# A change to a kernel

A Trainium2 kernel in raw Bass. Each change is traced through the code before it is run; then its result is given, and at the end why.

## The inputs

From the reference program:

~~~python
kernel_name = 'mk_adaln_ffn_d2_seqx_r8_23f270'
~~~

The reference program's inputs, by name, type and shape:

~~~text
x: float32 [2, 512, 128]
cond_1024: float32 [2, 128]
mask_Bx1x1xS_ff0: float32 [2, 1, 1, 512]
L0_cond_c_attn_w: float32 [128, 384]
L0_cond_c_attn_b: float32 [384]
L0_cond_c_proj_w: float32 [128, 128]
L0_cond_c_proj_b: float32 [128]
L0_cond_uk_w: float32 [128, 128]
L0_cond_uk_b: float32 [128]
L0_cond_uv_w: float32 [128, 128]
L0_cond_uv_b: float32 [128]
L0_ffn_expert_tokens: float32 [8, 128]
L0_ffn_W1: float32 [8, 128, 512]
L0_ffn_b1: float32 [8, 512]
L0_ffn_W2: float32 [8, 512, 512]
L0_ffn_b2: float32 [8, 512]
L0_ffn_W3: float32 [8, 512, 128]
L0_ffn_b3: float32 [8, 128]
L1_cond_weight: float32 [1, 128, 128, 1]
L1_ffn_gate_w: float32 [128, 8]
L1_ffn_c_fc: float32 [8, 128, 512]
L1_ffn_fc_bias: float32 [8, 1, 512]
L1_ffn_c_proj: float32 [8, 512, 128]
L1_ffn_proj_bias: float32 [8, 1, 128]
~~~

## The kernel

This version passes the check below. Parts that the changes do not touch are left out, as marked.

~~~python
from contextlib import ExitStack
import concourse.bass as bass
from concourse import mybir
ALU = mybir.AluOpType
ACT = mybir.ActivationFunctionType
F32 = mybir.dt.float32
BF16 = mybir.dt.bfloat16
F16 = mybir.dt.float16
I32 = mybir.dt.int32
U32 = mybir.dt.uint32
AX_X = mybir.AxisListType.X
P = 128
B, S, D = 2, 512, 128
R = S // P
H, HD = 16, 8
# ... lines 16 to 18 left out
E = 8
HID = 512
HC = HID // P
SM_SCALE = float(HD) ** -0.5
MASKED = -30000.0
Q_PART = (0, 0, 1, 1, 0, 2)
K_PART = (0, 1, 0, 1, 2, 0)
# ... lines 26 to 29 left out
IMG = 32
SLOTS0 = B * S
NB = (2 * B * S + E * (P - 1)) // P
# ... lines 33 to 38 stand in the diff
PRODUCTS = ((0, 0), (0, 1), (1, 0))
W_TILES = HC * HC + 2 * HC
W_EARLY = HC * HC + HC
W_RING = 4
LEAD, UNROLL = 3, 4
LOOPS = (NB - LEAD - 4) // UNROLL
REST = LEAD + LOOPS * UNROLL
DUMP1 = E * CAP
ROW_B1, ROW_B2, ROW_FC, ROW_QKV, ROW_PROJ, ROW_UK, ROW_UV, ROW_ET, ROW_IMG = (
    0, E * HC, 2 * E * HC, 3 * E * HC, 3 * E * HC + 3, 3 * E * HC + 4, 3 * E * HC + 5,
    3 * E * HC + 6, 3 * E * HC + 6 + E)
N_ROWS = ROW_IMG + B
# ... lines 51 to 56 left out
UNITS = score_units()
# ... lines 58 to 61 left out
def build(nc, x, cond, mask, attn_w, attn_b, proj_w, proj_b, uk_w, uk_b, uv_w, uv_b,
          et, W1, b1, W2, b2, W3, b3, l1w, gate_w, c_fc, fc_b, c_proj, pr_b, out):
    ctx = ExitStack()
    with ctx:
        def dram(name, shape, dt):
            return nc.dram_tensor(name, shape, dt).ap()
        def sem(name):
# ... lines 69 to 78 stand in the diff
        zeros = w2_sb[HC - 1][0]
# ... lines 80 to 87 stand in the diff
        tri = sb("tri", [P, P], BF16)
        onesb = sb("onesb", [P, P], BF16)
        cols = sb("cols", [P, N_ROWS])
        projb_bc = sb("projb_bc", [P, D])
        gate_sb = sb("gate_sb", [P, E])
        wc_sb = sb("wc_sb", [P, B, P])
        wcT_sb = sb("wcT_sb", [P, B, P])
# ... lines 95 to 101 stand in the diff
        top_v = sb("top_v", [P, B, R, 8])
        top_i = sb("top_i", [P, B, R, 8], U32)
        top_f = sb("top_f", [P, B, R, 8])
        oh = sb("oh", [P, 2, B, R, E])
# ... lines 106 to 109 left out
        pick = sb("pick", [P, 2, B, R, E])
        slot_f = sb("slot_f", [P, 2, B, R])
        rank_f = sb("rank_f", [P, 2, B, R])
        keep = sb("keep", [P, 2, B, R])
        slot0 = sb("slot0", [P, 2, B, R], I32)
        slot1 = sb("slot1", [P, 2, B, R], I32)
# ... lines 116 to 126 stand in the diff
        tab = sb("tab", [1, 2, NB], I32)
        with ExitStack() as at:
# ... lines 129 to 145 left out
                    sb(n, [P, P], F32, pre)[:, :] for n in ("lw", "sq", "uk", "uv", "ukT", "uvT"))
            p_ring = sb("p_ring", [P, P_RING, S], F32, at)
# ... lines 148 to 155 stand in the diff
            mA = sb("mA", [P, B, KC, H], F32, at)
            qa = sb("qa", [MAX_ROW, 2, G, S], BF16, at)
            ka = sb("ka", [MAX_ROW, 2, G, IMG + S], BF16, at)
            rows_sb = sb("rows_sb", [P, D], F32, at)
            proj_sb = sb("proj_sb", [P, D], F32, at)
# ... lines 161 to 172 left out
            rden = sb("rden", [P, H], F32, at)
        w3_sb = [[sb(f"w3_sb{k}{q}", [P, E * P], F16) for q in range(2)] for k in range(HC)]
        b3_sb = sb("b3_sb", [P, E * D])
# ... lines 176 to 192 stand in the diff
        def sems(names):
            return [sem(n) for n in names.split()]
        (x_in, rows_in, wqkv_in, uk_in, cond_in, mask_in, misc_in, b3_in, w_hi, w_lo, l1w_in,
         zero_out, const_out) = sems(
            "x_in rows_in wqkv_in uk_in cond_in mask_in misc_in b3_in w_hi w_lo l1w_in "
            "zero_out const_out")
        w_in = [sem(f"w_in{n}") for n in range(W_RING)]
        pool_step, dve_step, act_step, ident_ready, consts, zeroed = sems(
            "pool_step dve_step act_step ident_ready consts zeroed")
        (xT_done, xT_ready, cols_done, cols_ready, img_done, img_ready, qkv_done, qkv_ready, hi_ready,
         mid_ready, parts_ready, v_done, v_ready, simg_done, simg_ready, vimg_done, vimg_ready,
         var_ready, sqrt_ready, wc_ready, wcT_done, wcT_ready, mask_ready, kbd_ready, vplace_ready) = sems(
            "xT_done xT_ready cols_done cols_ready img_done img_ready qkv_done qkv_ready hi_ready "
            "mid_ready parts_ready v_done v_ready simg_done simg_ready vimg_done vimg_ready "
# ... lines 207 to 214 stand in the diff
            mm3_done, y_ready = sems(
                "sent0 tx_done xgT_ready mm1_done gelu1_done h1_ready mm2_done gelu2_done h2_ready "
                "mm3_done y_ready")
# ... lines 218 to 224 stand in the diff
                "th_ready sent1")
        tt_done, tgT_ready, fc_done, hT_ready, z_done, z_ready, r_ready, out_sent = sems(
# ... lines 227 to 233 stand in the diff
                nonlocal steps
                steps += 1
                ins.then_inc(stepped, 1)
                eng.wait_ge(stepped, steps)
# ... lines 238 to 279 left out
        def bank(n):
            return pair[n // 2][:, n % 2, :] if n < 4 else single[n - 4][:, :]
# ... lines 282 to 290 left out
        def block_of(j, c):
            return UNROLL * j + c, c % 2, UNROLL // 2 * j + c // 2
        def later(count, least):
            return not isinstance(count, int) or count >= least
        def table(eng, row, first, n):
            _, values = nc.values_load_multi_w_load_instructions(
                tab[0:1, row, bass.ds(first, n)], engines=[eng], min_val=0,
                max_val=(E - 1) if row == 0 else E * SLOTS0 - P,
                skip_runtime_bounds_check_because="the table's values are clamped when it is made")
            return values
        def w_tile(n):
# ... lines 302 to 308 left out
                return W1[:, :, cols_of(k)], [by_expert(t, cols_of(0)) for t in w1_sb[k]]
# ... lines 310 to 317 stand in the diff
            sp.dma_start(x_sb[:, :, :, :], x.rearrange("b (p r) d -> p b r d", r=R)).then_inc(x_in, 16)
            for at_row, n, src in (
# ... lines 320 to 328 left out
                sp.dma_start(rows_sb[at_row:at_row + n, :], src).then_inc(rows_in, 16)
            def store_parts(b):
                for i in range(2):
                    n = 2 * b + i
                    sp.wait_ge(parts_ready, n + 1)
                    rows, which = (k_rows_d[b], K_PART) if i else (q_rows_d[b], Q_PART)
                    width = IMG + S if i else S
                    for c, m in enumerate(which):
                        sp.dma_start(rows[c * HD:(c + 1) * HD].rearrange("d h t -> h d t"),
                                     part[:, n, m, 0:width]).then_inc(rows_out[n], 16)
# ... lines 339 to 363 left out
            def load_b(n):
                b, g = divmod(n, NG)
                if n >= 2:
                    sp.wait_ge(s_done, s_index(n - 1, 0))
# ... lines 368 to 370 left out
                sp.wait_ge(a_used, a_at[("maxT", n)] + 1)
# ... lines 372 to 380 left out
            sp.wait_ge(a_done, 1)
            sp.wait_ge(a_used, 1)
# ... lines 383 to 385 left out
                load_b(n)
# ... lines 387 to 440 stand in the diff
            sp.wait_ge(out_sent, 16 * B)
        @block.gpsimd
        def _(pool):
            step = stepper(pool, pool_step)
            step(pool.memset(ident[:, :], 0.0))
            pool.affine_select(out=ident[:, :], in_=ident[:, :], compare_op=ALU.not_equal, fill=1.0, base=0,
                               pattern=[[-1, P]], channel_multiplier=1).then_inc(ident_ready, 1)
# ... lines 448 to 453 left out
            pool.affine_select(out=identb[:, :], in_=identb[:, :], compare_op=ALU.not_equal, fill=1.0,
                               base=0, pattern=[[-1, P]], channel_multiplier=1)
            pool.affine_select(out=identh[:, :], in_=identh[:, :], compare_op=ALU.not_equal, fill=1.0,
                               base=0, pattern=[[-1, P]], channel_multiplier=1)
            pool.affine_select(out=causal_a[:, :], in_=causal_a[:, :], compare_op=ALU.is_ge, fill=MASKED,
                               base=0, pattern=[[-1, P]], channel_multiplier=1)
            pool.affine_select(out=causal_b[:, :], in_=causal_b[:, :], compare_op=ALU.is_ge, fill=MASKED,
                               base=0, pattern=[[1, P]], channel_multiplier=-1)
# ... lines 462 to 464 left out
            step(pool.affine_select(out=hmask[:, :], in_=hmask[:, :], compare_op=ALU.is_ge, fill=0.0,
                                    base=0, pattern=[[-HD, H]], channel_multiplier=1))
            step(pool.affine_select(out=hmask[:, :], in_=hmask[:, :], compare_op=ALU.is_ge, fill=0.0,
                                    base=HD - 1, pattern=[[HD, H]], channel_multiplier=-1))
# ... lines 469 to 474 left out
            any_f = {"allow_small_or_imprecise_dtypes": True}
            pool.iota(iota_e[:, :, :], [[0, R], [1, E]], base=0, channel_multiplier=0, **any_f)
            pool.iota(base0[:, :], [[SLOTS0, E]], base=0, channel_multiplier=0, **any_f)
# ... lines 478 to 483 stand in the diff
                    pool.wait_ge(w_lo, n - W_RING + 1)
                pool.dma_start(w_ring[n % W_RING][:, :, :], w_tile(n)[0].rearrange("e p n -> p e n")
                               ).then_inc(w_in[n % W_RING], 16)
            pool.wait_ge(qka_in[1], 32)
# ... lines 488 to 542 stand in the diff
            act.dma_start(uk_sb, uk_w).then_inc(uk_in, 16)
# ... lines 544 to 549 left out
            act.dma_start(proj_sb[:, :], proj_w).then_inc(misc_in, 16)
# ... lines 551 to 554 left out
            for n in range(2 * B):
                b, i = divmod(n, 2)
                w = IMG + S if i else S
                src = k32[:, b, :] if i else q32[:, b, :]
                act.wait_ge(qkv_ready, n + 1)
                act.copy(part[:, n, 0, 0:w], src).then_inc(hi_ready, 1)
                act.wait_ge(mid_ready, n + 1)
                act.copy(part[:, n, 1, 0:w], res[:, i, 0:w]).then_inc(act_step, 1)
# ... lines 563 to 569 stand in the diff
            for piece in schedule:
                if piece[0] != "s":
                    continue
                _, n, k = piece
# ... lines 574 to 576 left out
                act.wait_ge(s_done, v + 1)
                if k == 0:
                    if n >= 2:
                        act.wait_ge(pv_done, (n - 2) * KC + 1)
                    act.activation(pimg[:, n % 2, :], bank(4 + v % 3), ACT.Exp).then_inc(exp_done, 1)
                    continue
                w = p_index(n, k)
                if w >= P_RING:
                    act.wait_ge(pv_done, chunk_of(w - P_RING) + 1)
                kc, heads, _ = UNITS[k - 1]
                width = heads * (S - kc * P)
                act.activation(p_ring[:, w % P_RING, 0:width], bank(4 + v % 3)[:, 0:width], ACT.Exp
                               ).then_inc(exp_done, 1)
# ... lines 590 to 598 left out
            def gelu1(j, c, e):
                i, s, _ = block_of(j, c)
# ... lines 601 to 639 left out
        def _(pe):
# ... lines 641 to 743 left out
            for piece in schedule:
# ... lines 745 to 751 left out
                if a_at[piece] >= 2:
                    pe.wait_ge(a_used, a_at[piece] - 1)
                to = a_bank(piece)[:, 0, :]
                if kind == "score":
                    ins = score(*arg)
                elif kind == "maxT":
                    pe.wait_ge(m_parts, arg[0] + 1)
                    to = to.bitcast(BF16)
# ... lines 760 to 762 left out
                elif kind == "on":
                    b, r = arg
                    pe.wait_ge(o_ready, (b + 1) * NG)
                    for g in range(NG):
                        ins = tr(to[:, g * P:(g + 1) * P], o_sb[:, (b * NG + g) % O_RING, r::R], ident[:, :])
                elif kind == "onT":
                    b, r = arg
                    pe.wait_ge(a_used, a_at[("on", b, r)] + 1)
                    ins = tr(to[:, 0:P], on_sb[:, r % 2].rearrange("p h d -> p (h d)"), ident[:, :])
                elif kind == "aT":
# ... lines 773 to 789 stand in the diff
                    pe.wait_ge(cnt_ready, b + 1)
                    ins = mm(to[:, 0:E], tri[:, :], cntb[:, 0, b, :], start=True, stop=(b == 0))
# ... lines 792 to 796 left out
                ins.then_inc(a_done, 1)
            def transpose_x(j, c):
                i, s, turn = block_of(j, c)
                pe.wait_ge(xg_in[s], 16 * (turn + 1))
                if later(i, 1):
# ... lines 802 to 808 stand in the diff
                pe.wait_ge(xgT_ready, i + 1)
# ... lines 810 to 816 left out
            def second_layer(j, c, e):
                i, s, _ = block_of(j, c)
# ... lines 819 to 826 left out
            def transpose_z(j, c):
                i, _, _ = block_of(j, c)
# ... lines 829 to 834 left out
            def third_layer(j, c, e):
                i, s, _ = block_of(j, c)
# ... lines 837 to 881 left out
            for q in range(B * R):
# ... lines 883 to 887 left out
                mm(bank(q % 2)[:, D:2 * D], x_sb[:, b, r, :], wcT_sb[:, b, :], start=True, stop=True
                   ).then_inc(xc_done, 1)
                if q:
                    pe.wait_ge(xc_ready, q)
                    ins = mm(bank(2)[:, (q - 1) * E:q * E], xcT[:, (q - 1) // R, (q - 1) % R, :],
                             gate_sb[:, :], start=True, stop=True)
            pe.wait_ge(xc_ready, B * R)
# ... lines 895 to 898 left out
            for n in range(2 * B):
                to = bank(3)[:, n * E:(n + 1) * E]
# ... lines 901 to 904 left out
            def transpose_t(e):
                pe.wait_ge(tg_in[e % 2], 32 * (e // 2 + 1))
                if e >= 2:
# ... lines 908 to 914 stand in the diff
                for c in range(HC):
# ... lines 916 to 920 left out
            def project(e):
                pe.wait_ge(hT_ready, (e + 1) * HC)
                if e >= 2:
                    pe.wait_ge(z_ready, e - 1)
# ... lines 925 to 941 left out
        def _(dve):
            step = stepper(dve, dve_step)
            tt, ts, copy = dve.tensor_tensor, dve.tensor_scalar, dve.tensor_copy
# ... lines 945 to 1074 left out
            for piece in schedule:
# ... lines 1076 to 1090 left out
                flat = got[:, 0, :]
                if kind == "score":
                    n, t, hp = arg
                    b, g = divmod(n, NG)
                    dve.tensor_reduce(mA[:, b, t, g * G + 2 * hp:g * G + 2 * hp + 2],
                                      got[:, :, 0:(t + 1) * P], AX_X, ALU.max).then_inc(a_used, 1)
# ... lines 1097 to 1100 left out
                elif kind == "maxT":
# ... lines 1102 to 1104 left out
                    copy(mrow[:, n % 2, :], flat.bitcast(BF16)[0:3 * G, 0:S]).then_inc(a_used, 1)
                elif kind == "on":
                    b, r = arg
                    view = flat.rearrange("p (h c) -> p h c", c=32)
                    dve.wait_ge(a_used, a_at[piece])
                    step(dve.reciprocal(rden[:, :], view[:, :, HD]))
                    tt(on_sb[:, r % 2], view[:, :, 0:HD],
                       rden[:, :].rearrange("p (h o) -> p h o", o=1).broadcast_to([P, H, HD]), ALU.mult
# ... lines 1113 to 1133 stand in the diff
                    dve.wait_ge(a_used, a_at[piece] + 1)
                    choose(b)
                    step(tt(ohsum[:, b], oh[:, 0, b], oh[:, 1, b], ALU.add))
                    step(dve.tensor_reduce(cnt[:, 0, b, :], ohsum[:, b].rearrange("p r e -> p e r"), AX_X,
                                           ALU.add))
                    copy(cntb[:, 0, b, :], cnt[:, 0, b, :]).then_inc(cnt_ready, 1)
                elif kind == "count":
                    b, = arg
                    tt(rank[:, 0, b, 0, :], flat[:, 0:E], base0[:, :], ALU.add).then_inc(a_used, 1)
                    dve.wait_ge(a_used, a_at[piece] + 1)
                    for r in range(1, R):
                        step(tt(rank[:, 0, b, r, :], rank[:, 0, b, r - 1, :], ohsum[:, b, r - 1, :], ALU.add))
                    for k in range(2):
                        ins = tt(pick[:, k, b], oh[:, k, b], rank[:, 0, b], ALU.mult)
                    step(ins)
# ... lines 1149 to 1157 stand in the diff
                    step(dve.tensor_tensor_scan(cumb[:, :], nblk[:, :], nblk[:, :], 0.0, ALU.add, ALU.bypass))
                    wide = [1, NB, E]
                    step(tt(ended[:, :, :], cumb[0:1, :].rearrange("p (o e) -> p o e", o=1).broadcast_to(wide),
# ... lines 1161 to 1166 left out
                    step(ts(tabf[:, 3, :], tabf[:, 2, :], float(P), None, ALU.mult))
                    step(dve.scalar_tensor_tensor(out=tabf[:, 4, :], in0=tabf[:, 0, :], scalar=float(SLOTS0),
                                                  in1=tabf[:, 3, :], op0=ALU.mult, op1=ALU.add))
# ... lines 1170 to 1195 stand in the diff
                i, _, _ = block_of(j, c)
# ... lines 1197 to 1199 left out
                copy(z32[:, :], bank(3)).then_inc(z_copied, 1)
            def split_1(j, c):
                i, s, _ = block_of(j, c)
# ... lines 1203 to 1205 left out
                ts(h1[:, s, 0, :], h32[:, 0], IN_UP, None, ALU.mult).then_inc(hi1_ready, 1)
                dve.wait_ge(hi1_ready, i + 1)
                dve.scalar_tensor_tensor(out=h1[:, s, 1, :], in0=h32[:, 0], scalar=IN_UP, in1=h1[:, s, 0, :],
                                         op0=ALU.mult, op1=ALU.subtract).then_inc(h1_ready, 1)
            def split_2(j, c):
                i, s, _ = block_of(j, c)
# ... lines 1212 to 1214 left out
                ts(h2[:, s, 0, :], h32[:, 1], IN_UP, None, ALU.mult).then_inc(hi2_ready, 1)
                dve.wait_ge(hi2_ready, i + 1)
                dve.scalar_tensor_tensor(out=h2[:, s, 1, :], in0=h32[:, 1], scalar=IN_UP, in1=h2[:, s, 0, :],
                                         op0=ALU.mult, op1=ALU.subtract).then_inc(h2_ready, 1)
            def result(j, c, e):
                i, s, turn = block_of(j, c)
# ... lines 1221 to 1226 stand in the diff
            for n in range(W_EARLY, W_TILES):
                low_part(n)
            dve.wait_ge(tab_ready, 1)
# ... lines 1230 to 1252 left out
            for i in range(REST, NB):
# ... lines 1254 to 1256 left out
                if i + 2 < NB:
                    split_1(0, i + 2)
# ... lines 1259 to 1280 stand in the diff
                choose(b)
            step(dve.tensor_reduce(cnt[:, :, :, :].rearrange("p k b e -> p (k b) e"),
                                   oh[:, :, :, :, :].rearrange("p k b r e -> p (k b) e r"), AX_X, ALU.add))
            copy(cntb[:, :, :, :], cnt[:, :, :, :]).then_inc(cnt1_ready, 1)
            tt(dl[:, :, :], top_v[:, :, :, 0], top_v[:, :, :, 1], ALU.subtract).then_inc(dl_ready, 1)
# ... lines 1286 to 1291 left out
            whole = [P, 2 * B * R, E]
# ... lines 1293 to 1304 left out
            ts(flat3(slot1), flat3(slot_f), dump[:, 0:1], None, ALU.add).then_inc(slot1_ready, 1)
            dve.wait_ge(th_ready, 1)
            ts(p_sb[:, 0], th[:, :, :], 0.5, 0.5, ALU.mult, ALU.add)
            step(ts(p_sb[:, 1], th[:, :, :], -0.5, 0.5, ALU.mult, ALU.add))
            def copy_t(e):
# ... lines 1310 to 1320 stand in the diff
                tt(z_sb[0:LAST, e % 2, CT - 1, :], got[0:LAST, (CT - 1) * D:CT * D], prb_sb[0:LAST, e, :],
                   ALU.add).then_inc(z_ready, 1)
# ... lines 1323 to 1325 left out
            for e in range(E):
                if e + 2 < E:
                    copy_t(e + 2)
# ... lines 1329 to 1339 stand in the diff
        'L0_cond_c_proj_b', 'L0_cond_uk_w', 'L0_cond_uk_b', 'L0_cond_uv_w', 'L0_cond_uv_b',
# ... lines 1341 to 1361 left out
~~~

## The check

Each version is built for the chip and then run in the instruction-level simulator with its race detector on. The run must end, and the outputs must be finite and agree with the reference within bounds. A version can fail by a data race, a semaphore race, a deadlock, NaN or inf, wrong values, a read of memory that it has not written, or a refusal by the build. The simulator fills memory that was never written with NaN and refuses most reads of bytes that still belong to an earlier tile. The race detector takes semaphore waits and drains, with what follows from them, as order. Queue order serves between TensorE's matmuls and transposes, except in the row-tile case below; on another engine it does not order a compute instruction's write after an earlier compute instruction's read, whatever the distance. It also counts as data races, when nothing orders them, two engines on one PSUM bank and 32-partition quadrant, reads included; two matmuls from different row tiles of one tiling mode into one bank and quadrant; and two Pool instructions in which different Q7 cores both read or both write the same 16 partitions, the cores being counted from each operand's start partition. A wait on an engine's compute instruction covers its earlier compute instructions. Most reads of SBUF or PSUM bytes last written under another tensor's name are refused, padding included.

## Change 1, to the kernel above

~~~diff
--- before.py
+++ after.py
@@ -33,6 +33,8 @@
 CAP = int(1.25 * B * S * 2 / E)
 CT = -(-CAP // P)
 LAST = CAP - (CT - 1) * P
+CLEAR_ROWS = 16
+N_CLEAR = E * SLOTS0 // P // CLEAR_ROWS + 2
 IN_UP = 16.0
 W_UP = 128.0
 DOWN = 1.0 / (IN_UP * W_UP)
@@ -69,10 +71,10 @@
             return ctx.enter_context(nc.semaphore(name))
         q_rows_d = [dram(f"q_rows{b}", (MAX_ROW, H, S), BF16) for b in range(B)]
         k_rows_d = [dram(f"k_rows{b}", (ROWS, H, IMG + S), BF16) for b in range(B)]
-        x0_d = dram("x0_slots", (E * SLOTS0, 2 * D), F16)
-        y0_d = dram("y0_slots", (NB * P, D), F32)
-        x1_d = dram("x1_slots", (DUMP1 + P, D), F32)
-        y1_d = dram("y1_slots", (DUMP1 + P, D), F32)
+        x0_d = dram("x0_slots", (E * SLOTS0, 2 * D + 2), F16)
+        x1_d = dram("x1_slots", (DUMP1 + P, D + 1), F32)
+        y0_d = dram("y0_rows", (1 + 2 * B * S, D), F32)
+        y1_d = dram("y1_rows", (1 + 2 * B * S, D), F32)
         def sb(name, shape, dt=F32, stack=ctx):
             return stack.enter_context(nc.sbuf_tensor(name, shape, dt))
         w2_sb = [[sb(f"w2_sb{k}{q}", [P, E * HID], F16) for q in range(2)] for k in range(HC)]
@@ -80,8 +82,7 @@
         w1_sb = [[sb(f"w1_sb{m}{q}", [P, E * P], F16) for q in range(2)] for m in range(HC)]
         w_ring = [sb(f"w_ring{n}", [P, E, P]) for n in range(W_RING)]
         x_sb = sb("x_sb", [P, B, R, D])
-        a_sb = sb("a_sb", [P, B, R, D])
-        a16_sb = sb("a16_sb", [P, B, R, 2, D], F16)
+        sent = sb("sent", [P, B, 2, R, D + 1])
         ident = sb("ident", [P, P])
         identh = sb("identh", [P, P], F16)
         identb = sb("identb", [P, P], BF16)
@@ -95,7 +96,7 @@
         iota_e = sb("iota_e", [P, R, E])
         base0 = sb("base0", [P, E])
         base1 = sb("base1", [P, E])
-        tcut = sb("tcut", [P, E, SLOTS0 // P])
+        tcut = sb("tcut", [1, E, SLOTS0 // P])
         bidx = sb("bidx", [1, NB, E])
         dump = sb("dump", [P, 1])
         lg = sb("lg", [P, B, R, E])
@@ -116,11 +117,9 @@
         p_sb = sb("p_sb", [P, 2, B, R])
         dl = sb("dl", [P, B, R])
         th = sb("th", [P, B, R])
-        nbge = sb("nbge", [P, E, SLOTS0 // P])
-        nblk = sb("nblk", [P, E])
-        cumb = sb("cumb", [P, E])
-        shift = sb("shift", [P, E])
-        row0 = sb("row0", [P, 2, B, R], I32)
+        nbge = sb("nbge", [1, E, SLOTS0 // P])
+        nblk = sb("nblk", [1, E])
+        cumb = sb("cumb", [1, E])
         ended = sb("ended", [1, NB, E])
         endblk = sb("endblk", [1, NB, E])
         tabf = sb("tabf", [1, 5, NB])
@@ -148,8 +147,9 @@
             o_sb = sb("o_sb", [P, O_RING, S], F32, at)
             qb = sb("qb", [ROWS, 2, G, S], BF16, at)
             kb = sb("kb", [ROWS, 2, G, IMG + S], BF16, at)
-            onT = sb("onT", [P, B, R, P], F32, at)
-            aT = sb("aT", [P, B, R, P], F32, at)
+            a_sb = sb("a_sb", [P, R, D], F32, at)
+            onT = sb("onT", [P, R, P], F32, at)
+            aT = sb("aT", [P, R, P], F32, at)
             pimg = sb("pimg", [P, 2, S], F32, at)
             mrow = sb("mrow", [3 * G, 2, S], BF16, at)
             on_sb = sb("on_sb", [P, 2, H, HD], F32, at)
@@ -176,17 +176,20 @@
         fc_sb = sb("fc_sb", [P, E, HID])
         cp_sb = sb("cp_sb", [P, E, HC, D])
         prb_sb = sb("prb_sb", [P, E, D])
-        back = sb("back", [P, B, R, 2, D])
+        back = sb("back", [P, 2, B, R, D])
+        id_all = sb("id_all", [P, NB], I32)
+        id_now = sb("id_now", [P, 2], I32)
+        id1 = sb("id1", [P, 4, CT], I32)
         xcT = sb("xcT", [P, B, R, P])
         with ExitStack() as f0:
-            xg = sb("xg", [P, 2, 2, D], F16, f0)
+            xg = sb("xg", [P, 2, 2 * D + 2], F16, f0)
             xgT = sb("xgT", [P, 2, 2, P], F16, f0)
             h32 = sb("h32", [P, 2, HID], F32, f0)
             z32 = sb("z32", [P, HID], F32, f0)
             h1 = sb("h1", [P, 2, 2, HID], F16, f0)
             h2 = sb("h2", [P, 2, 2, HID], F16, f0)
             y_sb = sb("y_sb", [P, 2, D], F32, f0)
-        tg = sb("tg", [P, 2, CT, D])
+        tg = sb("tg", [P, 2, CT, D + 1])
         tgT = sb("tgT", [P, 2, CAP])
         hT = sb("hT", [P, 2, HC, CAP])
         z_sb = sb("z_sb", [P, 2, CT, D])
@@ -207,8 +210,8 @@
             "var_ready sqrt_ready wc_ready wcT_done wcT_ready mask_ready kbd_ready vplace_ready")
         rows_out = [sem(f"rows_out{n}") for n in range(2 * B)]
         krest_out = [sem(f"krest_out{b}") for b in range(B)]
-        a_done, a_used, m_parts, s_done, exp_done, pv_done, o_ready, cnt_ready, slot_ready, tab_ready, row0_ready = sems(
-            "a_done a_used m_parts s_done exp_done pv_done o_ready cnt_ready slot_ready tab_ready row0_ready")
+        a_done, a_used, m_parts, s_done, exp_done, pv_done, o_ready, cnt_ready, slot_ready, tab_ready = sems(
+            "a_done a_used m_parts s_done exp_done pv_done o_ready cnt_ready slot_ready tab_ready")
         qka_in = [sem(f"qka_in{n}") for n in range(2)]
         qkb_in = [sem(f"qkb_in{n}") for n in range(2)]
         sent0, tx_done, xgT_ready, mm1_done, gelu1_done, h1_ready, mm2_done, gelu2_done, h2_ready, \
@@ -218,7 +221,7 @@
         hi1_ready, hi2_ready, z_copied, tz_done = sems("hi1_ready hi2_ready z_copied tz_done")
         xg_in = [sem(f"xg_in{n}") for n in range(2)]
         y_out = [sem(f"y_out{n}") for n in range(2)]
-        back_in = [sem(f"back_in{n}") for n in range(B * R)]
+        back_in = [sem(f"back_in{n}") for n in range(B)]
         x1_ready, xc_done, xc_ready, lg_done, lg_ready, cnt1_ready, rank1_done, slot1_ready, dl_ready, \
             th_ready, sent1 = sems(
                 "x1_ready xc_done xc_ready lg_done lg_ready cnt1_ready rank1_done slot1_ready dl_ready "
@@ -227,7 +230,7 @@
             "tt_done tgT_ready fc_done hT_ready z_done z_ready r_ready out_sent")
         tg_in = [sem(f"tg_in{n}") for n in range(2)]
         z_out = [sem(f"z_out{n}") for n in range(2)]
-        back1_in = [sem(f"back1_in{n}") for n in range(B * R)]
+        back1_in = [sem(f"back1_in{n}") for n in range(B)]
         def stepper(eng, stepped):
             steps = 0
             def step(ins):
@@ -310,8 +313,6 @@
             return W3[:, cols_of(k), :], [by_expert(t, cols_of(0)) for t in w3_sb[k]]
         high_at = [12 + 4 * n for n in range(W_EARLY)]
         low_at = [v + 4 for v in high_at]
-        width = E * HID // (2 * D)
-        n_clear = E * SLOTS0 // P // width + 4
         block = ctx.enter_context(nc.Block())
         @block.sync
         def _(sp):
@@ -387,54 +388,44 @@
             def load_block(j, c, first):
                 i, s, _ = block_of(j, c)
                 if later(i, 2):
-                    sp.wait_ge(tx_done, i - 1)
-                sp.dma_start(xg[:, s].rearrange("p q d -> p (q d)"), x0_d[bass.ds(first, P), :]
+                    sp.wait_ge(xgT_ready, i - 1)
+                sp.dma_start(xg[:, s], x0_d[bass.ds(first, P), :]
                              ).then_inc(xg_in[s], 16)
-            def store_block(j, c):
-                i, s, _ = block_of(j, c)
-                sp.wait_ge(y_ready, i + 1)
-                sp.dma_start(y0_d[bass.ds(i * P, P), :], y_sb[:, s, :]).then_inc(y_out[s], 16)
+            def collect(src, signals):
+                by_token = src[1:].rearrange("(k b p r) d -> k b p r d", k=2, b=B, r=R)
+                for b in range(B):
+                    for k in range(2):
+                        sp.dma_start(back[:, k, b], by_token[k, b]).then_inc(signals[b], 16)
             sp.wait_ge(tab_ready, 1)
             sp.wait_ge(a_used, len(a_order))
             sp.wait_ge(sent0, 16 * B * R * 2)
-            first = table(mybir.EngineType.SP, 1, 0, LEAD + 4)
-            for i in range(4):
+            first = table(mybir.EngineType.SP, 1, 0, LEAD)
+            for i in range(LEAD):
                 load_block(0, i, first[i])
-            for i in range(LEAD):
-                load_block(0, i + 4, first[i + 4])
-                store_block(0, i)
             with sp.Fori(0, LOOPS) as j:
-                first = table(mybir.EngineType.SP, 1, UNROLL * j + (LEAD + 4), UNROLL)
+                first = table(mybir.EngineType.SP, 1, UNROLL * j + LEAD, UNROLL)
                 for n in range(UNROLL):
-                    load_block(j, LEAD + n + 4, first[n])
-                    store_block(j, LEAD + n)
-            first = table(mybir.EngineType.SP, 1, REST + 4, NB - REST - 4) if REST + 4 < NB else ()
+                    load_block(j, LEAD + n, first[n])
+            first = table(mybir.EngineType.SP, 1, REST, NB - REST)
             for i in range(REST, NB):
-                if i + 4 < NB:
-                    load_block(0, i + 4, first[i - REST])
-                store_block(0, i)
+                load_block(0, i, first[i - REST])
+            for s in range(2):
+                sp.wait_ge(y_out[s], 16 * ((NB - s + 1) // 2))
+            collect(y0_d, back_in)
             def load_expert(e):
                 if e >= 2:
-                    sp.wait_ge(tt_done, e - 1)
+                    sp.wait_ge(tgT_ready, e - 1)
                 whole = e * CAP + (CT - 1) * P
                 sp.dma_start(tg[:, e % 2, 0:CT - 1], x1_d[e * CAP:whole, :]
                              .rearrange("(c p) d -> p c d", p=P)).then_inc(tg_in[e % 2], 16)
                 sp.dma_start(tg[0:LAST, e % 2, CT - 1], x1_d[whole:whole + LAST, :]
                              ).then_inc(tg_in[e % 2], 16)
-            def store_expert(e):
-                sp.wait_ge(z_ready, e + 1)
-                whole = e * CAP + (CT - 1) * P
-                sp.dma_start(y1_d[e * CAP:whole, :].rearrange("(c p) d -> p c d", p=P),
-                             z_sb[:, e % 2, 0:CT - 1, :]).then_inc(z_out[e % 2], 16)
-                sp.dma_start(y1_d[whole:whole + LAST, :], z_sb[0:LAST, e % 2, CT - 1, :]
-                             ).then_inc(z_out[e % 2], 16)
             sp.wait_ge(sent1, 16 * B * R * 2)
-            load_expert(0)
-            load_expert(1)
             for e in range(E):
-                if e + 2 < E:
-                    load_expert(e + 2)
-                store_expert(e)
+                load_expert(e)
+            for s in range(2):
+                sp.wait_ge(z_out[s], 16 * CT * (E // 2))
+            collect(y1_d, back1_in)
             for b in range(B):
                 sp.wait_ge(r_ready, R * (b + 1))
                 sp.dma_start(out[b].rearrange("(p r) d -> p r d", r=R), x_sb[:, b]).then_inc(out_sent, 16)
@@ -478,6 +469,10 @@
             pool.iota(base1[:, :], [[CAP, E]], base=0, channel_multiplier=0, **any_f)
             pool.iota(tcut[:, :, :], [[0, E], [P, SLOTS0 // P]], base=0, channel_multiplier=0, **any_f)
             pool.iota(bidx[:, :, :], [[1, NB], [0, E]], base=0, channel_multiplier=0, **any_f)
+            for b in range(B):
+                for k in range(2):
+                    pool.iota(sent[:, b, k].bitcast(I32)[:, :, D], [[1, R]], base=1 + (k * B + b) * S,
+                              channel_multiplier=R)
             pool.iota(dump[:, :], [[0, 1]], base=DUMP1, channel_multiplier=1, **any_f).then_inc(consts, 1)
             def load_weights(n):
                 if n >= W_RING:
@@ -488,55 +483,53 @@
             for n in range(W_RING):
                 load_weights(n)
             pool.wait_ge(zeroed, 1)
-            x0_clear = x0_d.rearrange("(n p w) d -> n p (w d)", p=P, w=width)
-            x1_clear = x1_d[0:DUMP1].rearrange("(p w) d -> p (w d)", p=P)
-            half = DUMP1 // P * D // 2
-            clears = [(x0_clear[n], zeros[:, :]) for n in range(E * SLOTS0 // P // width)]
-            clears += [(x1_clear[:, n * half:(n + 1) * half], zeros[:, 0:2 * half].bitcast(F32))
-                       for n in range(2)]
-            clears += [(t[DUMP1:, :], zeros[:, 0:2 * D].bitcast(F32)) for t in (x1_d, y1_d)]
+            x0_clear = x0_d.rearrange("(n p w) c -> n p w c", p=P, w=CLEAR_ROWS)
+            x1_clear = x1_d[0:DUMP1].rearrange("(p w) d -> p w d", p=P)
+            y1_clear = y1_d[1:].rearrange("(p w) d -> p w d", p=P)
+            def zero_rows(n, width):
+                return zeros[:, 0:width].rearrange("p (o c) -> p o c", o=1).broadcast_to([P, n, width])
+            clears = [(x0_clear[n], zero_rows(CLEAR_ROWS, 2 * D + 2)) for n in range(N_CLEAR - 2)]
+            clears += [(x1_clear, zero_rows(DUMP1 // P, 2 * D + 2).bitcast(F32)),
+                       (y1_clear, zero_rows(2 * B * S // P, 2 * D).bitcast(F32))]
             for n in range(W_TILES - W_RING):
                 load_weights(n + W_RING)
                 if n < len(clears):
                     pool.dma_start(*clears[n]).then_inc(zero_out, 16)
-            def parts16(b, r):
-                return a16_sb[:, b, r].rearrange("p q d -> p (q d)")
-            def dispatch(b, rows, slots, dst, signal):
+            def dispatch(b, slots, dst, signal):
                 for r in range(R):
                     for k in range(2):
+                        row = sent[:, b, k, r, :]
                         pool.indirect_dma_start(
                             dst, bass.IndirectOffsetOnAxis(ap=slots[:, k, b, r:r + 1], axis=0),
-                            rows(b, r), None).then_inc(signal, 16)
+                            row.bitcast(F16) if dst is x0_d else row, None).then_inc(signal, 16)
+            pool.wait_ge(zero_out, 16 * N_CLEAR)
             pool.wait_ge(slot_ready, 1)
-            dispatch(0, parts16, slot0, x0_d, sent0)
+            dispatch(0, slot0, x0_d, sent0)
             pool.wait_ge(slot_ready, 2)
             pool.dma_start(b3_sb[:, :], b3.rearrange("e d -> (e d)").partition_broadcast(P)
                            ).then_inc(b3_in, 16)
-            dispatch(1, parts16, slot0, x0_d, sent0)
+            dispatch(1, slot0, x0_d, sent0)
             pool.wait_ge(a_used, len(a_order))
             pool.dma_start(fc_sb[:, :, :], c_fc.rearrange("e p n -> p e n")).then_inc(l1w_in, 16)
             pool.dma_start(cp_sb[:, :, :, :], c_proj.rearrange("e (c p) n -> p e c n", p=P)
                            ).then_inc(l1w_in, 16)
             pool.dma_start(prb_sb[:, :, :].rearrange("p e d -> p (e d)"),
                            pr_b.rearrange("e o d -> (e o d)").partition_broadcast(P)).then_inc(l1w_in, 16)
-            def collect(slots, src, signals):
-                for b in range(B):
-                    for r in range(R):
-                        for k in range(2):
-                            pool.indirect_dma_start(
-                                back[:, b, r, k, :], None, src,
-                                bass.IndirectOffsetOnAxis(ap=slots[:, k, b, r:r + 1], axis=0)
-                            ).then_inc(signals[b * R + r], 16)
-            for s in range(2):
-                pool.wait_ge(y_out[s], 16 * ((NB - s + 1) // 2))
-            pool.wait_ge(row0_ready, 1)
-            collect(row0, y0_d, back_in)
+            for i in range(NB):
+                pool.wait_ge(y_ready, i + 1)
+                pool.indirect_dma_start(
+                    y0_d, bass.IndirectOffsetOnAxis(ap=id_now[:, i % 2:i % 2 + 1], axis=0),
+                    y_sb[:, i % 2, :], None).then_inc(y_out[i % 2], 16)
             pool.wait_ge(slot1_ready, 1)
             for b in range(B):
-                dispatch(b, lambda b, r: a_sb[:, b, r, :], slot1, x1_d, sent1)
-            for s in range(2):
-                pool.wait_ge(z_out[s], 32 * (E // 2))
-            collect(slot1, y1_d, back1_in)
+                dispatch(b, slot1, x1_d, sent1)
+            for e in range(E):
+                pool.wait_ge(z_ready, e + 1)
+                for c in range(CT):
+                    k = P if c < CT - 1 else LAST
+                    pool.indirect_dma_start(
+                        y1_d, bass.IndirectOffsetOnAxis(ap=id1[0:k, e % 4, c:c + 1], axis=0),
+                        z_sb[0:k, e % 2, c, :], None).then_inc(z_out[e % 2], 16)
         @block.scalar
         def _(act):
             act.dma_start(wqkv[:, :], attn_w).then_inc(wqkv_in, 16)
@@ -563,7 +556,7 @@
             def high_part(n):
                 act.wait_ge(w_in[n % W_RING], 16 * (n // W_RING + 1))
                 if n == (HC - 1) * HC:
-                    act.wait_ge(zero_out, 16 * n_clear)
+                    act.wait_ge(zero_out, 16 * N_CLEAR)
                 act.activation(w_tile(n)[1][0], w_ring[n % W_RING][:, :, :], ACT.Copy, scale=W_UP
                                ).then_inc(w_hi, 1)
             act.wait_ge(parts_ready, 2 * B)
@@ -773,17 +766,17 @@
                     b, = arg
                     pe.wait_ge(misc_in, 64)
                     pe.wait_ge(a_used, a_at[("onT", b, R - 1)] + 1)
-                    ins = mm(to, proj_sb[:, :], onT[:, b].rearrange("p r q -> p (r q)"), start=True, stop=True)
+                    ins = mm(to, proj_sb[:, :], onT[:, :, :].rearrange("p r q -> p (r q)"), start=True, stop=True)
                 elif kind == "a":
                     b, = arg
                     for r in range(R):
-                        ins = mm(to[:, r * P:(r + 1) * P], onT[:, b, r, :], proj_sb[:, :], start=True,
+                        ins = mm(to[:, r * P:(r + 1) * P], onT[:, r, :], proj_sb[:, :], start=True,
                                  stop=True)
                 elif kind == "route":
                     b, = arg
                     pe.wait_ge(a_used, a_at[("aT", b)] + 1)
                     for r in range(R):
-                        ins = mm(to[:, r * E:(r + 1) * E], aT[:, b, r, :], cols[:, ROW_ET:ROW_ET + E],
+                        ins = mm(to[:, r * E:(r + 1) * E], aT[:, r, :], cols[:, ROW_ET:ROW_ET + E],
                                  start=True, stop=True)
                 elif kind == "count":
                     b, = arg
@@ -802,7 +795,7 @@
                     pe.wait_ge(xgT_ready, i)
                 to = bank(0).bitcast(F16)
                 for q in range(2):
-                    ins = tr(to[:, q * P:(q + 1) * P], xg[:, s, q, :], identh[:, :])
+                    ins = tr(to[:, q * P:(q + 1) * P], xg[:, s, q * D:(q + 1) * D], identh[:, :])
                 ins.then_inc(tx_done, 1)
             def first_layer(j, c, e):
                 i, s, _ = block_of(j, c)
@@ -908,7 +901,7 @@
                     pe.wait_ge(tgT_ready, e - 1)
                 for c in range(CT):
                     k = P if c < CT - 1 else LAST
-                    ins = tr(bank(e % 2)[:, c * P:c * P + k], tg[0:k, e % 2, c, :], ident[0:k, 0:k])
+                    ins = tr(bank(e % 2)[:, c * P:c * P + k], tg[0:k, e % 2, c, 0:D], ident[0:k, 0:k])
                 ins.then_inc(tt_done, 1)
             def hidden(e):
                 pe.wait_ge(tgT_ready, e + 1)
@@ -1113,21 +1106,22 @@
                        ).then_inc(a_used, 1)
                 elif kind == "onT":
                     b, r = arg
-                    copy(onT[:, b, r, :], flat[:, 0:P]).then_inc(a_used, 1)
+                    copy(onT[:, r, :], flat[:, 0:P]).then_inc(a_used, 1)
                 elif kind == "aT":
                     b, = arg
-                    ts(aT[:, b].rearrange("p r q -> p (r q)"), flat, cols[:, ROW_PROJ:ROW_PROJ + 1], None,
+                    ts(aT[:, :, :].rearrange("p r q -> p (r q)"), flat, cols[:, ROW_PROJ:ROW_PROJ + 1], None,
                        ALU.add).then_inc(a_used, 1)
                 elif kind == "a":
                     b, = arg
-                    tt(a_sb[:, b], flat.rearrange("p (r d) -> p r d", r=R),
+                    tt(a_sb[:, :, :], flat.rearrange("p (r d) -> p r d", r=R),
                        projb_bc[:, :].rearrange("p (o d) -> p o d", o=1).broadcast_to([P, R, D]), ALU.add
                        ).then_inc(a_used, 1)
                     dve.wait_ge(a_used, a_at[piece] + 1)
-                    step(ts(a16_sb[:, b, :, 0, :], a_sb[:, b], IN_UP, None, ALU.mult))
-                    step(dve.scalar_tensor_tensor(out=a16_sb[:, b, :, 1, :], in0=a_sb[:, b], scalar=IN_UP,
-                                                  in1=a16_sb[:, b, :, 0, :], op0=ALU.mult,
-                                                  op1=ALU.subtract))
+                    parts, again = (sent[:, b, k].bitcast(F16) for k in range(2))
+                    step(ts(parts[:, :, 0:D], a_sb[:, :, :], IN_UP, None, ALU.mult))
+                    step(dve.scalar_tensor_tensor(out=parts[:, :, D:2 * D], in0=a_sb[:, :, :], scalar=IN_UP,
+                                                  in1=parts[:, :, 0:D], op0=ALU.mult, op1=ALU.subtract))
+                    copy(again[:, :, 0:2 * D], parts[:, :, 0:2 * D])
                 elif kind == "route":
                     b, = arg
                     copy(lg[:, b].rearrange("p r e -> p (r e)"), flat[:, 0:R * E]).then_inc(a_used, 1)
@@ -1149,9 +1143,9 @@
                     step(dve.tensor_reduce(slot_f[:, :, b, :], pick[:, :, b], AX_X, ALU.add))
                     copy(slot0[:, :, b, :], slot_f[:, :, b, :]).then_inc(slot_ready, 1)
                 else:
-                    tot = flat[:, 0:E]
+                    tot = flat[0:1, 0:E]
                     tt(nbge[:, :, :], tcut[:, :, :],
-                       tot.rearrange("p (e o) -> p e o", o=1).broadcast_to([P, E, SLOTS0 // P]), ALU.is_lt
+                       tot.rearrange("p (e o) -> p e o", o=1).broadcast_to([1, E, SLOTS0 // P]), ALU.is_lt
                        ).then_inc(a_used, 1)
                     dve.wait_ge(a_used, a_at[piece] + 1)
                     step(dve.tensor_reduce(nblk[:, :], nbge[:, :, :], AX_X, ALU.add))
@@ -1170,26 +1164,12 @@
                     ts(tab[:, 0, :], tabf[:, 0, :], float(E - 1), None, ALU.min)
                     ts(tab[:, 1, :], tabf[:, 4, :], float(E * SLOTS0 - P), None, ALU.min
                        ).then_inc(tab_ready, 1)
-                    step(tt(shift[:, :], cumb[:, :], nblk[:, :], ALU.subtract))
-                    step(dve.scalar_tensor_tensor(out=shift[:, :], in0=shift[:, :], scalar=float(P),
-                                                  in1=base0[:, :], op0=ALU.mult, op1=ALU.subtract))
-                    for k in range(2):
-                        for b in range(B):
-                            ins = tt(pick[:, k, b], oh[:, k, b],
-                                     shift[:, :].rearrange("p (o e) -> p o e", o=1).broadcast_to([P, R, E]),
-                                     ALU.mult)
-                    step(ins)
-                    every = "p k b r -> p (k b r)"
-                    step(dve.tensor_reduce(rank_f[:, :, :, :].rearrange(every),
-                                           pick[:, :, :, :, :].rearrange("p k b r e -> p (k b r) e"), AX_X,
-                                           ALU.add))
-                    tt(row0[:, :, :, :].rearrange(every), slot_f[:, :, :, :].rearrange(every),
-                       rank_f[:, :, :, :].rearrange(every), ALU.add).then_inc(row0_ready, 1)
             def copy_x(j, c):
                 i, s, _ = block_of(j, c)
                 dve.wait_ge(tx_done, i + 1)
                 if later(i, 2):
                     dve.wait_ge(mm1_done, i - 1)
+                copy(id_all[:, bass.ds(i, 1)], xg[:, s, 2 * D:].bitcast(I32))
                 copy(xgT[:, s].rearrange("p q n -> p (q n)"), bank(0).bitcast(F16)[:, 0:2 * P]
                      ).then_inc(xgT_ready, 1)
             def copy_z(j, c):
@@ -1221,6 +1201,8 @@
                 dve.wait_ge(mm3_done, i + 1)
                 if later(i, 2):
                     dve.wait_ge(y_out[s], 16 * turn)
+                dve.wait_ge(xgT_ready, i + 1)
+                copy(id_now[:, s:s + 1], id_all[:, bass.ds(i, 1)])
                 dve.scalar_tensor_tensor(out=y_sb[:, s, :], in0=bank(5)[:, 0:D], scalar=DOWN,
                                          in1=b3_sb[:, bass.ds(e * D, D)], op0=ALU.mult, op1=ALU.add
                                          ).then_inc(y_ready, 1)
@@ -1259,22 +1241,23 @@
                 result(0, i - 1, of[i - REST])
                 split_2(0, i)
             result(0, NB - 1, of[NB - REST])
+            def copy_xc(q):
+                b, r = divmod(q, R)
+                dve.wait_ge(xc_done, q + 1)
+                copy(sent[:, b, :, r, 0:D],
+                     bank(q % 2)[:, 0:D].rearrange("p (o d) -> p o d", o=1).broadcast_to([P, 2, D]))
+                copy(xcT[:, b, r, :], bank(q % 2)[:, D:2 * D]).then_inc(xc_ready, 1)
             for q in range(B * R):
                 b, r = divmod(q, R)
-                dve.wait_ge(back_in[q], 32)
-                step(tt(back[:, b, r, 0, :], back[:, b, r, 0, :], back[:, b, r, 1, :], ALU.add))
-                dve.scalar_tensor_tensor(out=x_sb[:, b, r, :], in0=back[:, b, r, 0, :], scalar=0.5,
+                if r == 0:
+                    dve.wait_ge(back_in[b], 32)
+                    step(tt(back[:, 0, b], back[:, 0, b], back[:, 1, b], ALU.add))
+                dve.scalar_tensor_tensor(out=x_sb[:, b, r, :], in0=back[:, 0, b, r, :], scalar=0.5,
                                          in1=x_sb[:, b, r, :], op0=ALU.mult, op1=ALU.add
                                          ).then_inc(x1_ready, 1)
                 if q:
-                    give_xc = divmod(q - 1, R)
-                    dve.wait_ge(xc_done, q)
-                    copy(a_sb[:, give_xc[0], give_xc[1], :], bank((q - 1) % 2)[:, 0:D])
-                    copy(xcT[:, give_xc[0], give_xc[1], :], bank((q - 1) % 2)[:, D:2 * D]
-                         ).then_inc(xc_ready, 1)
-            dve.wait_ge(xc_done, B * R)
-            copy(a_sb[:, B - 1, R - 1, :], bank((B * R - 1) % 2)[:, 0:D])
-            copy(xcT[:, B - 1, R - 1, :], bank((B * R - 1) % 2)[:, D:2 * D]).then_inc(xc_ready, 1)
+                    copy_xc(q - 1)
+            copy_xc(B * R - 1)
             dve.wait_ge(lg_done, 1)
             step(copy(lg[:, :, :, :].rearrange("p b r e -> p (b r e)"), bank(2)[:, 0:B * R * E]))
             for b in range(B):
@@ -1310,11 +1293,16 @@
                 dve.wait_ge(tt_done, e + 1)
                 if e >= 2:
                     dve.wait_ge(fc_done, (e - 1) * HC)
+                if e >= 4:
+                    dve.wait_ge(z_out[e % 2], 16 * CT * (e // 2 - 1))
+                ids = tg[:, e % 2].bitcast(I32)
+                copy(id1[:, e % 4, 0:CT - 1], ids[:, 0:CT - 1, D])
+                copy(id1[0:LAST, e % 4, CT - 1:CT], ids[0:LAST, CT - 1, D:D + 1])
                 copy(tgT[:, e % 2, :], bank(e % 2)[:, 0:CAP]).then_inc(tgT_ready, 1)
             def add_bias(e):
                 dve.wait_ge(z_done, e + 1)
                 if e >= 2:
-                    dve.wait_ge(z_out[e % 2], 32 * (e // 2))
+                    dve.wait_ge(z_out[e % 2], 16 * CT * (e // 2))
                 got = bank(4 + e % 2)
                 tt(z_sb[:, e % 2, 0:CT - 1, :], got[:, 0:(CT - 1) * D].rearrange("p (c d) -> p c d", d=D),
                    prb_sb[:, e:e + 1, :].broadcast_to([P, CT - 1, D]), ALU.add)
@@ -1329,11 +1317,12 @@
                 add_bias(e)
             for q in range(B * R):
                 b, r = divmod(q, R)
-                dve.wait_ge(back1_in[q], 32)
-                step(dve.scalar_tensor_tensor(out=x_sb[:, b, r, :], in0=back[:, b, r, 0, :],
+                if r == 0:
+                    dve.wait_ge(back1_in[b], 32)
+                step(dve.scalar_tensor_tensor(out=x_sb[:, b, r, :], in0=back[:, 0, b, r, :],
                                               scalar=p_sb[:, 0, b, r:r + 1], in1=x_sb[:, b, r, :],
                                               op0=ALU.mult, op1=ALU.add))
-                dve.scalar_tensor_tensor(out=x_sb[:, b, r, :], in0=back[:, b, r, 1, :],
+                dve.scalar_tensor_tensor(out=x_sb[:, b, r, :], in0=back[:, 1, b, r, :],
                                          scalar=p_sb[:, 1, b, r:r + 1], in1=x_sb[:, b, r, :],
                                          op0=ALU.mult, op1=ALU.add).then_inc(r_ready, 1)
 _INS = ['x', 'cond_1024', 'mask_Bx1x1xS_ff0', 'L0_cond_c_attn_w', 'L0_cond_c_attn_b', 'L0_cond_c_proj_w',
~~~

### Trace

1. Hunks in order.
- Constants: `CLEAR_ROWS`, `N_CLEAR`.
- DRAM: `x0_d` rows 258 F16, `x1_d` rows 129 F32; `y0_d`, `y1_d` become 2049 token rows.
- SBUF: `sent` replaces `a16_sb` and the persistent `a_sb`. `a_sb`, `onT`, `aT` become single-batch in `at`. `tcut`, `nbge`, `nblk`, `cumb` take one partition. `shift` and `row0` go. `back` is reordered; `id_all`, `id_now`, `id1` are new; `xg`, `tg` widen.
- Semaphores: `row0_ready` goes, `back_in` and `back1_in` are per batch.
- SP: loads only, then `collect`.
- Pool: id iotas, new clears, scatters of y and z.
- ACT: `N_CLEAR`. PE: new slices.
- DVE: fills `sent`, drops the row0 arithmetic, copies ids, `copy_xc`, new `z_out` counts.

2. Numbers. CAP = 320, CT = 3, LAST = 64, SLOTS0 = 1024, NB = 3064 // 128 = 23, LOOPS = 4, REST = 19, DUMP1 = 2560. N_CLEAR = 8192/128/16 + 2 = 6. `clears` holds 4 + 2 = 6. The issuing loop has 24 - 4 = 20 trips, so all six go out and `zero_out` reaches 96. ACT's wait at n = 12 needs 96; clear 5 is issued at n = 5, while tile 12 is loaded at n = 8. No cycle.

3. Clear shapes. `x0_clear[n]` is [128,16,258] F16 and the source matches. `x1_clear` is [128,20,129] F32; the source [128,20,258] F16 bitcasts to 129. `y1_clear` is [128,16,128]; 256 F16 make 128 F32. The middle step is 0 on the source only, and the Trainium skill's DMA page allows a source to repeat. Rows of `x1_d` from 2560 are uncleared, but loads end at 7*320 + 256 + 64 = 2560. `pool.wait_ge(zero_out, 16 * N_CLEAR)` orders the clears before every scatter.

4. Do the ids match the gather? The iota gives 1 + (k*2+b)*512 + 4p + r. `src[1:]` viewed as `(k b p r)` gives (k*2+b)*512 + 4p + r after row 0. They agree, with maximum 2048. As F16 halves (0x0800, 0) or as an F32 denormal an id is finite. It sits at F32 column 128, which is F16 columns 256 and 257; `parts` writes 0:256 and `xg[:, s, 2 * D:]` reads 256:258. Offset s*258 + 256 is even, so the I32 view is aligned.

5. Who orders the iota before Pool's own DMA reads `sent`? The iotas precede the `dump` iota with `consts`. DVE uses `base0` in `count` before `slot_ready`; its wait on `consts` is in omitted lines. Pool waits on `slot_ready`, which also covers the unstepped `copy(again...)`, an earlier DVE instruction. The old `a16_sb` had to be complete at that same point.

6. Single-batch `a_sb`: both readers are inside `step`, so a write for b = 1 follows waited reads. `onT` for b = 1 is written after PE's later piece; if `aT` and `a` of b = 0 precede it in the schedule, that `a_done` covers them. The schedule is left out. `on` for b = 1 waits for `o_ready` 2*NG and `dispatch(0, ...)` goes out on its own before batch 1, which fits that order but does not prove it.

7. Block loads. SP loads 0..2, then j = 0: 3..6, j = 3: 15..18, then 19..22. Table starts are 3, 7, 11, 15, 19 and the last read has 4 entries. Slots (3+n)%2 equal i%2. Load i waits `xgT_ready` i-1, meaning block i-2 has been copied; the id copy stands before that increment, so both readers of `xg` are done. `copy_x` waits `tx_done`, whose PE instruction waited `xg_in`. There is no circular wait.

8. `id_all`, `id_now`. `result` waits `xgT_ready` i+1, which covers the DVE write of column i. For i = 2, `y_out[0]` must reach 16: scatter 0 is finished, so `id_now` column 0 and `y_sb` are free. For i = 22, it must reach 176, eleven scatters. Pool waits `y_ready` i+1, and the id copy is earlier on DVE. No two scatters of one `y_out` semaphore overlap. Totals 12*16 and 11*16 match SP's wait.

9. Coverage of `y0_d`. Every one of 2048 pairs has an uncapped slot and its id, so rows 1..2048 are written. Padding has id 0 and goes to row 0, which `src[1:]` never reads. Surplus blocks are clamped to row 8064, normally cleared; if filled they recompute the same rows under expert 7.

10. Row 0 is named repeatedly: within one scatter and by scatters 21 and 22, between which Pool waits for no completion. Is that a race? The page on DMA says one duplicate's data lands, and nobody reads it. Across DMAs, the previous dispatch to `x1_d` also sent dropped tokens of equal p to one row `DUMP1 + p` from unordered DMAs, if this input drops such pairs. Whether it does, and whether the detector compares scattered addresses, is not shown. This stays open as a possible report, not an effect on values.

11. `copy_xc` rewrites `sent` columns 0:D only. It follows `back_in[0]`, which follows SP's `sent0` wait of 256, so the first dispatch is finished. The output [128,2,128] matches the broadcast PSUM input. Dispatch 1 follows `slot1_ready`. Column D survives.

12. `back`: two DMAs per batch give 32, and DVE waits 32 at r == 0. The sum is stepped and lands in k = 0. The second collect follows `z_ready` from DVE, so earlier reads are ordered. In layer 1, k = 0 and 1 use `p_sb` 0 and 1. Dropped pairs read the zeros from `y1_clear`.

13. Experts. Load e waits `tgT_ready` e-1, covering both the PE transpose and the id copies. `ids[:, 0:CT-1, D]` is [128,2]; the last chunk uses 64 partitions, which were loaded. Each expert gives `z_out` 48. `add_bias(4)` waits 96: experts 0 and 2. `copy_t(4)` waits 48: expert 0, the last user of `id1` slot 0. Expert 2 scatters only after `add_bias(2)` waited for 48, so its increments cannot stand in. `copy_t(e+2)` in trip e needs experts up to e-2, already sent by Pool. SP's 16*3*4 = 192 is right.

14. One-partition totals: `tot = flat[0:1, 0:E]` matches [1,8,8] operands; `cumb` was already read at 0:1. The removed stepped block guarded nothing else printed: `pick` was read under `step`, and later `slot_f` writes come after the `back_in` chain. `row0_ready` has no remaining printed wait.

15. Space. `sent` is 8256 bytes against 8192 removed; ids add 148 against 96 for `shift` and `row0`; `at` shrinks by 2048; `xg` and `tg` grow by 8 and 24. Growth is small, and the total cannot be formed. `a_sb` now lies under later tensors such as `cp_sb`, loaded after `slot_ready` 2, by when its stepped reads are over. ACT's wait before `w3_sb` is omitted.

16. Weighing. No certain fault appears. The riskiest new access is `id_now` shared with an in-flight scatter; `dve.wait_ge(y_out[s], 16 * turn)` closes it. Left over are the unordered writes to row 0, as a possible race report, and the omitted schedule behind `onT`. The forecast is a pass.

Verdict before the run: it passes the check (chance of passing: 75 in 100).

### Result

The version failed with a data race.

~~~text
RaceCondition: Single-core race (core 0)
WRITE(y0_rows) without proper synchronization with prior op WRITE(y0_rows) that updates y_out0 to 144, but this WRITE only waited on y_out0 >= 128. Both are SDMA packets (numbered per (queue, engine) ring, over the whole run, in the order their producers registered them): prior is packets on SWDGE queue 0 (qPoolDynamic) engines 1,2,3,4,5,6,7,8,9,10,11,12,13,14,15 (#66 on engine 0); current is packets on SWDGE queue 0 (qPoolDynamic) engines 0,1,2,3,4,5,6,7,8,9,10,11,12,13,14,15 (#67 on engine 0): the two DMAs spray these bytes over their engines differently (or the simulator does not know which [cut]
Prior Instruction I-571 :  PL DMACopy out=[dt.float32@y0_rows_set:[[128, 2049], [1, 128]]] in=[dt.float32@y_sb_set:[[256, 128], [1, 128]], dt.int32@id_now_set:[[2, 128], [1, 1]], R[Pool_last_index_569]] queue=qPoolDynamic mode=Copy oob_is_err=True cce_op=AluOpType.bypass single_packet=False ant_dge_precooked=False  update:S[y_out0]+=16
Current Instruction I-575 :  PL DMACopy out=[dt.float32@y0_rows_set:[[128, 2049], [1, 128]]] in=[dt.float32@y_sb_set+128:[[256, 128], [1, 128]], dt.int32@id_now_set+1:[[2, 128], [1, 1]], R[Pool_last_index_573]] queue=qPoolDynamic mode=Copy oob_is_err=True cce_op=AluOpType.bypass single_packet=False ant_dge_precooked=False  update:S[y_out1]+=16
~~~

## Trying a fix

Step 10 left this open. Prior, 144 on `y_out0`, is scatter 16; current, on `y_out1`, is 17, having waited only for 128. The message is cut. Each scatter must wait for its predecessor; `y1_d` scatters send padding to row 0 likewise.

~~~diff
--- before.py
+++ after.py
@@ -518,4 +518,6 @@
             for i in range(NB):
                 pool.wait_ge(y_ready, i + 1)
+                if i:
+                    pool.wait_ge(y_out[(i - 1) % 2], 16 * ((i + 1) // 2))
                 pool.indirect_dma_start(
                     y0_d, bass.IndirectOffsetOnAxis(ap=id_now[:, i % 2:i % 2 + 1], axis=0),
@@ -527,4 +529,8 @@
                 pool.wait_ge(z_ready, e + 1)
                 for c in range(CT):
+                    if c:
+                        pool.wait_ge(z_out[e % 2], 16 * (CT * (e // 2) + c))
+                    elif e:
+                        pool.wait_ge(z_out[(e - 1) % 2], 16 * CT * ((e + 1) // 2))
                     k = P if c < CT - 1 else LAST
                     pool.indirect_dma_start(
~~~

Scatter 17 now waits for `y_out[0]` at 144, so scatter 16 has landed; each scatter into `y1_d` waits for the one before it, across chunks and experts. Every count is reached by scatters already issued, so no circular wait arises, and totals and space are unchanged. The remaining risk is a fault in the second layer that the first report hid; the printed counts there agree, so a pass is likely. Chance of passing: 83 in 100.

The patched version passed the check.

The run confirms that the `y_out` report is gone and that the whole version passes; the patched version was not run on a chip. The patch cures the race with real completion waits. "Each scatter must wait for its predecessor" is too strong: only scatters that share a destination row need it. It gives up the overlap of neighbouring scatters, full blocks included. The `z_out` waits were not tested alone.

## Why change 1 failed

Empty slots of `x0_d` stay zero from the clears, so a loaded padding row carries id 0, and its scatter writes row 0 of `y0_d`. The report prints no row: that scatters 16 and 17 meet on row 0 is read from the code, and the patch, which orders every neighbouring pair, does not single that row out. Before the change, `y0_d[bass.ds(i * P, P), :]` gave every block rows of its own. By the Trainium skill's DMA page, one queue does not order a DMA's write after an earlier DMA's write; the completion semaphore does. On row 0 only the checker objects: `src[1:]` never reads it, so a chip would keep some padding value that is never used (not run).

The trace in hindsight. Step 10 found the place: "Row 0 is named repeatedly", but among scatters of different blocks it named only 21 and 22. It left the matter open. Step 16's "No certain fault appears" and its forecast of a pass were wrong, and the access it called the riskiest, `id_now`, is not the one that failed. Harmless values were allowed to outweigh a check that counts unordered writes as a race.

The comparison with `DUMP1 + p` did not help, since it depends on tokens being dropped, while padding or repeated rows are certain here: 23 blocks hold 2944 rows for 2048 pairs, so 896 rows are not needed and at least seven blocks cannot be wholly distinct pairs. Which blocks these are depends on the input. Step 8's waits were right, but they order scatter 17 after 15 and 14, not after 16.

Step 13 missed the same hazard in `y1_d`. A slot of `x1_d` that no token fills has id 0; the 2560 slots for at most 2048 pairs leave at least 512 such slots. The `for c in range(CT)` scatters ran with no wait between them. The patched version orders these too. No run shows the `y1_d` fault being reported.

To carry over. When a change turns block stores into scatters by id, find which row the padding ids name and whether two scatters in flight can both write it. Two Pool scatters' writes to one unread dump row still count as a data race in this check unless a completion wait or an explicit Pool drain separates them; scatters that can be in flight together may instead use different dump rows.
